# A change to a kernel

A Trainium2 kernel in raw Bass. Each change is traced through the code before it is run; then its result is given, and at the end why.

## The inputs

From the reference program:

~~~python
kernel_name = 'mk_gnn_preln_d1_gnn_r8_fece94'
_drawn_inputs = setup_inputs
def setup_inputs(seed: int=0):
    np.random.seed(seed)
    _w = jnp.asarray
    def _rec_inputs():
        import jax
        import jax.numpy as jnp
        _gk = jax.random.key(seed)
        x = -6.415e-05 + 1 * jax.random.normal(jax.random.fold_in(_gk, 1), (1250, 1024), jnp.float32)
        _s = jax.random.randint(jax.random.fold_in(_gk, 2), (20000,), 0, 1250, jnp.int32)
        _d = jax.random.randint(jax.random.fold_in(_gk, 3), (20000,), 0, 1250, jnp.int32)
        _loop = jnp.arange(1250, dtype=jnp.int32)
        src = jnp.concatenate([_s, _d, _loop])
        dst = jnp.concatenate([_d, _s, _loop])
        _o = jnp.argsort(dst, stable=True)
        src = src[_o]
        dst = dst[_o]
        return (x, src, dst)
    x, src, dst = _rec_inputs()
    def _L0_gnn_setup():
        import jax, jax.numpy as jnp
        import numpy as np
        N_NODES = 1250
        N_EDGES = 10000
        D = 1024
        def _sage_sum(h, src, dst, Ws, Wn, b):
            h_neigh = jax.ops.segment_sum(h[src], dst, num_segments=N_NODES)
            return h @ Ws + h_neigh @ Wn + b
        key = jax.random.key(seed)
        ks = jax.random.split(key, 8)
        s = 1.0 / np.sqrt(D)
        x = jax.random.normal(ks[0], (N_NODES, D), dtype=jnp.float32)
        edge_index = jax.random.randint(ks[1], (2, N_EDGES), 0, N_NODES, dtype=jnp.int32)
        Ws1 = jax.random.normal(ks[2], (D, D), dtype=jnp.float32) * s
        Wn1 = jax.random.normal(ks[3], (D, D), dtype=jnp.float32) * s
        b1 = jnp.zeros((D,), dtype=jnp.float32)
        Ws2 = jax.random.normal(ks[4], (D, D), dtype=jnp.float32) * s
        Wn2 = jax.random.normal(ks[5], (D, D), dtype=jnp.float32) * s
        b2 = jnp.zeros((D,), dtype=jnp.float32)
        return {'x': x, 'edge_index': edge_index, 'Ws1': Ws1, 'Wn1': Wn1, 'b1': b1, 'Ws2': Ws2, 'Wn2': Wn2, 'b2': b2}
    _L0_gnn_all = _L0_gnn_setup()
    _L0_gnn_in = {k: v for k, v in _L0_gnn_all.items() if k in ('Ws1', 'Wn1', 'b1', 'Ws2', 'Wn2', 'b2')}
    del _L0_gnn_all
    return {'x': x, 'src': src, 'dst': dst, 'L0_gnn_Ws1': _L0_gnn_in['Ws1'], 'L0_gnn_Wn1': _L0_gnn_in['Wn1'], 'L0_gnn_b1': _L0_gnn_in['b1'], 'L0_gnn_Ws2': _L0_gnn_in['Ws2'], 'L0_gnn_Wn2': _L0_gnn_in['Wn2'], 'L0_gnn_b2': _L0_gnn_in['b2']}
def setup_inputs(seed=0):
    import zlib
    import numpy as np
    out = dict(_drawn_inputs(seed))
    spreads = {'L0_gnn_b1': (0.0, 0.8), 'L0_gnn_b2': (0.0, 0.8)}
    factors = {}
    for name, (base, spread) in spreads.items():
        noise = np.random.default_rng([zlib.crc32(name.encode()), seed]).standard_normal(out[name].shape)
        drawn = base * np.exp(spread * noise) if base else spread * noise
        out[name] = jnp.asarray(drawn.astype(out[name].dtype))
    for name, factor in factors.items():
        out[name] = (out[name] * factor).astype(out[name].dtype)
    return out
~~~

## The kernel

This version passes the check below. Parts that the changes do not touch are left out, as marked.

~~~python
import concourse.bass as bass
from concourse import mybir
from contextlib import ExitStack
F32 = mybir.dt.float32
F32R = mybir.dt.float32r
F16 = mybir.dt.float16
I32 = mybir.dt.int32
ALU = mybir.AluOpType
ACT = mybir.ActivationFunctionType
P = 128
N = 1250
D = 1024
E = 41250
KF = D // P
NT = -(-N // P)
LAST = N - (NT - 1) * P
NPAD = NT * P
HALF = D // 2
HI, LO = 0, 1
PRODUCTS = ((HI, HI), (HI, LO), (LO, HI))
CH = ((0, 416), (416, 416), (832, 418))
WIN = 16
NW = NPAD // WIN
WPT = P // WIN
ROW = 5
ROWX = 16
EROWS = E // ROW
SAMPLE = 3
EP = 125
EPP = E // EP
RPP = EPP // ROW
NSAMP = RPP // SAMPLE
KEY = WIN + 2
ANY = 8
NCOL = NT * WIN
GROUP = 3
NG = -(-NW // GROUP)
HOT = 4
NS = NW // 2
SPW = WPT // 2
SLAB_LAG = 6
EPS = 1e-5
EARLY = 8
LEAD, SPAN = 0, 80
LO_LAG = 8
HOT_AHEAD = 3
KB = KF // 2
MB = NT // 2
ROWS2 = MB * P
LEFT = {1: ((0, 0), (1, 1), ALU.add), 2: ((1, 0), (1, 1), ALU.add), 3: ((0, 0),), 4: ((1, 1),),
        5: ((0, 0), (0, 1), ALU.add), 6: ((1, 0), (0, 0), ALU.subtract), 7: ((0, 1), (1, 1), ALU.subtract)}
RIGHT = {1: ((0, 0), (1, 1), ALU.add), 2: ((0, 0),), 3: ((0, 1), (1, 1), ALU.subtract), 4: ((1, 0), (0, 0), ALU.subtract),
         5: ((1, 1),), 6: ((0, 0), (0, 1), ALU.add), 7: ((1, 0), (1, 1), ALU.add)}
TARGETS = {1: ((0, 0, ALU.add), (1, 1, ALU.add)), 2: ((1, 0, ALU.add), (1, 1, ALU.subtract)),
           3: ((0, 1, ALU.add), (1, 1, ALU.add)), 4: ((0, 0, ALU.add), (1, 0, ALU.add)),
           5: ((0, 0, ALU.subtract), (0, 1, ALU.add)), 6: ((1, 1, ALU.add),), 7: ((0, 0, ALU.add),)}
SEQUENCE = (("s", 3), ("s", 6), ("y", 7), ("s", 7), ("y", 4), ("s", 4), ("y", 1), ("s", 1), ("y", 5), ("s", 5),
            ("y", 2), ("s", 2), ("y", 3), ("y", 6))
STEPS = len(SEQUENCE) * KB
PARTIALS = len(SEQUENCE) * MB
BANKS2 = (6, 7, 0, 1, 2, 3, 4, 5)
PREP = 5
QUARTERS = ((0, 0), (1, 1), (0, 1), (1, 0))
SUMS = (1, 3, 6, 4, 7)
BATCHES = tuple((what, k) for what in ("s", "y") for k in range(KB))
NSUMS = len(BATCHES) * len(SUMS)
PARTS = 2 * (KF - 1) - 1
LOAD_AT = 2
def new_left(p):
    return p == 0 or SEQUENCE[p - 1][1] != SEQUENCE[p][1]
def left_number(p, k):
    return sum(new_left(q) for q in range(p)) * KB - (not new_left(p)) * KB + k
def left_is_sum(p):
    return len(LEFT[SEQUENCE[p][1]]) == 3
def right_is_sum(p):
    return len(RIGHT[SEQUENCE[p][1]]) == 3
def left_sums(p):
    return sum(KB for q in range(p + 1) if new_left(q) and left_is_sum(q))
def right_sums(n):
    return sum(right_is_sum(q // KB) for q in range(n))
def sum_of(n):
    what, m = SEQUENCE[n // KB]
    return BATCHES.index((what, n % KB)) * len(SUMS) + SUMS.index(m)
def prepared(part):
    return [i for i in range(NSUMS) if 1 + i * PARTS // NSUMS == part]
def evictions():
    seen = set()
    for p, (what, m) in enumerate(SEQUENCE):
        blocks = [(what, row, col) for row, col, _ in TARGETS[m]]
        for i in range(MB):
            for row, col, op in TARGETS[m]:
                yield p, i, row, col, op, "ACT" if what == "y" and (what, row, col) not in seen else "DVE"
        seen.update(blocks)
def evicted(engine, g):
    return sum(e[5] == engine and e[0] * MB + e[1] <= g for e in evictions())
def writes_of(what, row, col, i):
    seen, found = {"ACT": 0, "DVE": 0}, []
    for p, j, r, c, _, engine in evictions():
        seen[engine] += 1
        if (SEQUENCE[p][0], r, c, j) == (what, row, col, i):
            found.append((p, engine, seen[engine]))
    return found
def up(size):
    return -(-size // 32) * 32
def rows_of(t):
    return LAST if t == NT - 1 else P
def group_of(w):
    return w // GROUP
def last_of_group(w):
    return w % GROUP == GROUP - 1 or w == NW - 1
def slab_sequence():
    for i in (*range(EARLY, NT - 2), (NT - 2, NT - 1), (NT, NT + 1), *range(NT + 2, 2 * NT - 2)):
        tiles = i if isinstance(i, tuple) else (i,)
        yield from (("y1", tile, k) for k in range(KF) for tile in tiles)
    a, b = 2 * NT - 2, 2 * NT - 1
    yield from (("y1", i, k) for i in (a, b) for k in (5, 6))
    yield from (("y1", i, k) for i in (a, b) for k in (7, 0, 1, 2, 3, 4))
def first_slab(i):
    return 5 if i >= 2 * NT - 2 else 0
def last_slab(i):
    return 4 if i >= 2 * NT - 2 else KF - 1
def stage1_order():
    order, w = [], 0
    for n, slab in enumerate(slab_sequence()):
        order.append(slab)
        while w < NW and LEAD + (group_of(w) + 1) * GROUP * SPAN // NW <= n:
            order.append(("count", w))
            w += 1
    return order[:-12] + [("check",)] + order[-12:]
def y1_ends():
    events = stage1_order()
    return {max(p for p, e in enumerate(events) if e[:2] == ("y1", i)): i for i in range(EARLY, 2 * NT)}
def sync_order():
    ends = y1_ends()
    yield ("windows", EARLY - 1)
    for p, event in enumerate(stage1_order()):
        if event[:2] == ("y1", NT - 1):
            yield ("slab", event[2])
            if event[2] == 2:
                yield ("windows", EARLY)
        if event == ("y1", 2 * NT - 1, 6):
            yield ("w_st", 0)
        if p in ends and ends[p] == NT - 1:
            yield ("windows", EARLY + 1)
def scalar_order():
    ends = y1_ends()
    slabs = [p for p, event in enumerate(stage1_order()) if event[:2] == ("y1", NT - 1)]
    for p, event in enumerate(stage1_order()):
        if p in ends:
            yield ("y1", ends[p])
        if event[0] == "count" and last_of_group(event[1]):
            yield ("count", group_of(event[1]))
        if p - SLAB_LAG in slabs:
            yield ("slab", slabs.index(p - SLAB_LAG))
def vector_order():
    yield from (("hot", u) for u in range(HOT_AHEAD))
    slabs = [p for p, event in enumerate(stage1_order()) if event[:2] == ("y1", NT - 1)]
    for p, event in enumerate(stage1_order()):
        if event[0] == "count" and event[1] % 2 == 0 and event[1] // 2 + HOT_AHEAD < NS:
            yield ("hot", event[1] // 2 + HOT_AHEAD)
        if p - LO_LAG in slabs:
            yield ("slab", slabs.index(p - LO_LAG))
def gnn_kernel(nc, x, src, dst, ws1, wn1, b1, ws2, wn2, b2, out):
    edge_rows = nc.dram_tensor("edge_rows", (EROWS + P + 3, ROWX), F16, kind="Internal").ap()
    y1_dram = nc.dram_tensor("y1_dram", (N, D), F32, kind="Internal").ap()
    sums_dram = nc.dram_tensor("sums_dram", (NSUMS, P, 2, HALF), F32, kind="Internal").ap()
    ctx = ExitStack()
    with ctx:
        base = up(nc.sbuf_base)
        def at(name, shape, dt, offset):
            return nc.alloc_sbuf_tensor_at(name, shape, dt, offset=base + offset)
        def sem(name):
            return ctx.enter_context(nc.semaphore(name))
# ... lines 174 to 176 left out
        HT = at("HT", [P, 2, KF, NPAD], F32R, 0)
        AT = at("AT", [P, NT, NPAD], F32R, AT0)
        xin = at("xin", [P, NT, D], F32, AT0)
        hbuf = at("hbuf", [P, 2, D], F32, AT0 + NT * D * 4)
        W = at("W", [P, KF, 2, HALF], F32R, W0)
# ... lines 182 to 185 left out
        HOT_END = o
        iota_m = at("iota_m", [P, P, 2], F16, o); o += up(P * 2 * 2)
        iota_n = at("iota_n", [P, NCOL, 2], F16, o); o += up(NCOL * 2 * 2)
        window_edges = at("window_edges", [P, NW, ROWX], F16, o); o += up(NW * ROWX * 2)
        pair_m = at("pair_m", [P, NS, ROW, 2], F16, o); o += up(NS * ROW * 2 * 2)
        pair_key = at("pair_key", [P, NS, ROW, 2], F16, o); o += up(NS * ROW * 2 * 2)
        win_start = at("win_start", [P, NW], F16, o); o += up(NW * 2)
        row_f = at("row_f", [1, NW], F32, o); o += up(NW * 4)
        row_i = at("row_i", [1, NW], I32, o); o += up(NW * 4)
        ident = at("ident", [P, P], F32, o); o += up(P * 4)
        edge_f16 = at("edge_f16", [EP, RPP, ROWX], F16, o); o += up(RPP * ROWX * 2)
        edge_ints = at("edge_ints", [EP, 2, EPP], I32, o); o += up(2 * EPP * 4)
        src_parts = at("src_parts", [EP, 2, EPP], I32, o); o += up(2 * EPP * 4)
        samples = at("samples", [EP, NSAMP, NW], F16, o); o += up(NSAMP * NW * 2)
        pad_row = at("pad_row", [P, ROWX], F16, o); o += up(ROWX * 2)
        assert o <= W0, o - W0
        any_cols = at("any_cols", [P, NT, P], F32, R0)
        o = R0 + NT * P * 4
        edges = at("edges", [EP, RPP, 3, ROW], F32, o); o += up(EPP * 3 * 4)
        any_m = at("any_m", [P, 2, P], F16, o); o += up(2 * P * 2)
# ... lines 206 to 242 left out
        minus_half = at("minus_half", [P, 1], F32, o); o += 32
        flag_f = at("flag_f", [P, 1], F32, o); o += 32
        flag = at("flag", [1, 1], I32, o); o += 32
        assert base + o <= nc.sbuf_usable_end, (base + o, nc.sbuf_usable_end)
        PS = ctx.enter_context(nc.psum_tensor("PS", [P, 8, 512], F32))
        PSF = PS[:, :, :].rearrange("p b n -> p (b n)")
        edges_in = sem("edges_in"); consts_in = sem("consts_in"); b2_in = sem("b2_in")
        x_in_t = [sem(f"x_in_{t}") for t in range(NT)]; x_in_first = sem("x_in_first")
        setup = sem("setup"); pool_self = sem("pool_self"); dve_self = sem("dve_self"); act_self = sem("act_self")
        src_split = sem("src_split"); edges_cast = sem("edges_cast"); rows_saved = sem("rows_saved")
        sampled = sem("sampled"); counted = sem("counted"); row_found = sem("row_found")
        windows_in = [sem(f"windows_in_{a}") for a in range(NT)]
        clipped = sem("clipped"); rebased = sem("rebased")
        warm = sem("warm"); var_ready = sem("var_ready"); norm_self = sem("norm_self"); norm_ready = sem("norm_ready")
        h_ready = sem("h_ready"); h_turned = sem("h_turned"); ht_hi = sem("ht_hi"); ht_lo = sem("ht_lo")
        w_raw = [sem(f"w_raw_{k}") for k in range(KF)]
        w_hi = sem("w_hi"); w_lo = sem("w_lo"); w_used = sem("w_used")
        iotas = sem("iotas"); hot_ready = sem("hot_ready"); hot_free = sem("hot_free"); counts_saved = sem("counts_saved")
# ... lines 261 to 276 left out
        COUNT_BANKS = (4, 5)
        ACH = ((0, 4), (4, 4), (8, 2))
        CHBANK = ((0, 1, 2), (3, 4, 5))
        def h1_block(row, col, k):
            return h1T[:, col * KB + k, row * ROWS2:(row + 1) * ROWS2]
        def result(what, row, col, i):
            return (s2 if what == "s" else y2)[:, row * MB + i, col * HALF:(col + 1) * HALF]
        def wait_step(engine, n):
            p, k = divmod(n, KB)
            if k == KB - 1:
                engine.wait_ge(tile_done, (p + 1) * MB)
            else:
                engine.wait_ge(step_done, p * (KB - 1) + k + 1)
        block = ctx.enter_context(nc.Block())
        @block.sync
        def _(sp):
            def slab_used(k):
                if k == KF - 1:
                    sp.wait_ge(y1_done, NT)
                else:
                    sp.wait_ge(w_used, k + 1)
            def load_w(m, half, k):
                sp.dma_start(W_raw[:, k, LO, :],
                             m[k * P:(k + 1) * P, half * HALF:(half + 1) * HALF]).then_inc(w_raw[k], 16)
            def load_x_tile(t):
                r = rows_of(t)
                sp.dma_start(xin[:r, t, :], x[t * P:t * P + r, :]).then_inc(x_in_t[t], 16)
            sp.dma_start(xin[:, 0, 0:HALF], x[0:P, 0:HALF]).then_inc(x_in_first, 16)
            sp.dma_start(xin[:, 0, HALF:D], x[0:P, HALF:D]).then_inc(x_in_t[0], 16)
            load_w(wn1, 0, 0)
            load_w(wn1, 0, 1)
            load_x_tile(1)
            for k in range(2, KF):
                load_w(wn1, 0, k)
            sp.dma_start(edge_ints[:, 0, :], src.rearrange("(p e) -> p e", p=EP)).then_inc(edges_in, 16)
            sp.dma_start(edge_ints[:, 1, :], dst.rearrange("(p e) -> p e", p=EP)).then_inc(edges_in, 16)
            for t in range(2, NT):
                load_x_tile(t)
            with nc.allow_non_contiguous_dma("4 KB bias as a column for each feature tile"):
                sp.dma_start(b1_sb[:, :], b1.rearrange("(k p) -> p k", p=P)).then_inc(consts_in, 16)
            sp.wait_ge(setup, 2)
            sp.dma_start(edge_rows[EROWS:EROWS + P, :], pad_row[:, :]).then_inc(rows_saved, 16)
            sp.wait_ge(edges_cast, 3)
            sp.dma_start(edge_rows[0:EROWS, :].rearrange("(p r) c -> p (r c)", p=EP),
                         edge_f16[:, :, :].rearrange("p r c -> p (r c)")).then_inc(rows_saved, 16)
            def load_windows(a):
                _, rows = nc.values_load_multi_w_load_instructions(
                    row_i[0:1, a * WPT:(a + 1) * WPT], engines=(mybir.EngineType.SP,), min_val=0, max_val=EROWS,
                    skip_runtime_bounds_check_because="a count of sampled edges times 3, less 3 and at least 0: at most EROWS - 3")
                for j in range(WPT):
                    sp.dma_start(window_edges[:, a * WPT + j, :],
                                 edge_rows[bass.ds(rows[j], P), :]).then_inc(windows_in[a], 16)
            sp.wait_ge(rows_saved, 32)
            sp.wait_ge(row_found, 1)
            for a in range(EARLY - 1):
                load_windows(a)
            def load_w_st():
                sp.dma_start(W_st_raw[:, LO, :, :], ws1[:, 0:P].rearrange("(k p) c -> p k c", p=P)).then_inc(wst_in, 16)
# ... lines 335 to 345 left out
            with sp.If(redo != 0):
                sp.wait_ge(counts_saved, NG)
                for t in range(NT):
                    sp.wait_ge(g_saved, t + 1)
                    sp.dma_start(AT[:, :, t * P:(t + 1) * P].bitcast(F32), any_cols[:, :, :]).then_inc(g_written, 16)
            def quarter(what, row, col, k, to):
                return sp.dma_start(to, (ws2 if what == "s" else wn2)[row * HALF + k * P:row * HALF + (k + 1) * P,
                                                                      col * HALF:(col + 1) * HALF])
            def load_quarters(batch):
                what, k = BATCHES[batch]
                sp.wait_ge(prep_summed, batch * len(SUMS))
                for q, (row, col) in enumerate(QUARTERS):
                    quarter(what, row, col, k, quarters[:, q, :]).then_inc(quarter_in[q], 16)
            def store_sums(part):
                for i in prepared(part):
                    sp.wait_ge(prep_lo, i + 1)
                    sp.dma_start(sums_dram[i, :, :, :], prep[:, i % PREP, :, :].bitcast(F32)).then_inc(prep_stored[i % PREP], 16)
                    batch, q = divmod(i, len(SUMS))
                    if q == LOAD_AT and batch + 1 < len(BATCHES):
                        load_quarters(batch + 1)
# ... lines 366 to 368 left out
            def load_right(n):
                if n >= KB:
                    wait_step(sp, n - KB)
                elif n == KB - 1:
                    sp.wait_ge(h1_done, KF)
                if right_is_sum(n // KB):
                    sp.dma_start(right[:, KB - 1 - n % KB, :, :].bitcast(F32), sums_dram[sum_of(n), :, :, :]).then_inc(right_in[n % KB], 16)
                else:
                    what, m = SEQUENCE[n // KB]
                    quarter(what, *RIGHT[m][0], n % KB, right_sum[:, KB - 1 - n % KB, LO, :]).then_inc(right_in[n % KB], 16)
            def load_x(half, t):
                r = rows_of(t)
                sp.dma_start(s2[:r, t, half * HALF:(half + 1) * HALF],
                             x[t * P:t * P + r, half * HALF:(half + 1) * HALF]).then_inc(x2_in[half], 16)
# ... lines 383 to 387 left out
            for half in (1, 0):
                sp.dma_start(b2_sb[:, half, :], b2[half * HALF:(half + 1) * HALF].partition_broadcast(P)).then_inc(b2_in, 16)
            for t in range(NT):
                load_x(1, t)
# ... lines 392 to 400 left out
                    sp.dma_start(out[t * P:t * P + r, half * HALF:(half + 1) * HALF],
                                 s2[:r, t, half * HALF:(half + 1) * HALF]).then_inc(out_saved, 16)
            sp.wait_ge(out_saved, 2 * NT * 16)
        @block.gpsimd
        def _(pool):
            nc.gpsimd.memset(unused[:, 5:6], 0.0).then_inc(warm, 1)
            nc.gpsimd.memset(minus_half[:, :], -0.5).then_inc(pool_self, 1)
            nc.gpsimd.memset(pad_row[:, :], -1.0).then_inc(setup, 1)
            nc.gpsimd.memset(edge_f16[:, :, 3 * ROW:ROWX], 0.0).then_inc(setup, 1)
            nc.gpsimd.iota(win_start[:, :], pattern=[[WIN, NW]], base=0, channel_multiplier=0,
                           allow_small_or_imprecise_dtypes=True).then_inc(setup, 1)
            nc.gpsimd.memset(unused[:, 0:1], 0.0).then_inc(hot_free, 2 * HOT)
            nc.gpsimd.memset(unused[:, 2:3], 0.0).then_inc(y1_freed, Y1_BANKS)
            nc.gpsimd.memset(unused[:, 3:4], 0.0).then_inc(h1_freed, 3 + 1)
            nc.gpsimd.memset(ident[:, :], 0.0).then_inc(pool_self, 1)
            pool.wait_ge(pool_self, 2)
            nc.gpsimd.affine_select(out=ident[:, :], in_=ident[:, :], compare_op=ALU.not_equal, fill=1.0,
                                    base=0, pattern=[[-1, P]], channel_multiplier=1).then_inc(setup, 1)
            nc.gpsimd.memset(ones_f16[:, :], 1.0).then_inc(setup, 1)
            nc.gpsimd.memset(ones[:, :], 1.0).then_inc(setup, 1)
            def w_low(n, k):
                pool.wait_ge(w_hi, n + 1)
                nc.gpsimd.tensor_tensor(W[:, k, LO, :], W_raw[:, k, LO, :], W[:, k, HI, :].bitcast(F32),
                                        ALU.subtract).then_inc(w_lo, 1)
            def scale_and_bias(t):
                r, m = rows_of(t), mv[:rows_of(t), t % 2, :]
                pool.wait_ge(var_ready, t + 1)
                if t >= 2:
                    pool.wait_ge(h_ready, t - 1)
                nc.gpsimd.tensor_tensor(norm[:r, t % 2, 1:2], m[:, 1:2], minus_half[:r, :], ALU.pow).then_inc(norm_self, 1)
                pool.wait_ge(norm_self, t + 1)
                nc.gpsimd.tensor_tensor(norm[:r, t % 2, 0:1], m[:, 0:1], norm[:r, t % 2, 1:2], ALU.mult).then_inc(norm_ready, 1)
            scale_and_bias(0)
            w_low(0, 0)
# ... lines 435 to 443 left out
                if t == 4:
                    nc.gpsimd.iota(iota_m[:, :, :], pattern=[[1, P], [0, 2]], base=0, channel_multiplier=0,
                                   allow_small_or_imprecise_dtypes=True).then_inc(iotas, 1)
                if t == 5:
                    nc.gpsimd.iota(iota_n[:, :, :], pattern=[[KEY, NT], [1, WIN], [0, 2]], base=0, channel_multiplier=0,
                                   allow_small_or_imprecise_dtypes=True).then_inc(iotas, 1)
            for a in range(NT):
                pool.wait_ge(windows_in[a], WPT * 16)
                rows = window_edges[:, a * WPT:(a + 1) * WPT, :]
                place = rows[:, :, 2 * ROW:3 * ROW]
                def in_pairs(field):
                    return rows[:, :, field * ROW:(field + 1) * ROW].rearrange("p (u e) i -> p u e i", e=2)
                def pairs(tile):
                    return tile[:, a * SPW:(a + 1) * SPW, :, :].rearrange("p u i e -> p u e i")
                nc.gpsimd.tensor_copy(pairs(pair_m), in_pairs(0))
                nc.gpsimd.tensor_tensor(place, place, win_start[:, a * WPT:(a + 1) * WPT].unsqueeze(2).to_broadcast([P, WPT, ROW]),
                                        ALU.subtract).then_inc(clipped, 1)
                pool.wait_ge(clipped, 2 * a + 1)
                nc.gpsimd.tensor_scalar(place, place, -1.0, float(WIN), ALU.max, ALU.min).then_inc(clipped, 1)
                pool.wait_ge(clipped, 2 * a + 2)
                nc.gpsimd.tensor_tensor(pairs(pair_key), in_pairs(1), in_pairs(2), ALU.add).then_inc(rebased, 1)
            def prepare_sum(i):
                batch, (a, b, op) = i // len(SUMS), RIGHT[SUMS[i % len(SUMS)]]
                for block_ in (a, b):
                    pool.wait_ge(quarter_in[QUARTERS.index(block_)], 16 * (batch + 1))
                if i >= PREP:
                    pool.wait_ge(prep_stored[i % PREP], 16 * (i // PREP))
                nc.gpsimd.tensor_tensor(prep_sum[:, i % PREP, LO, :], quarters[:, QUARTERS.index(a), :],
                                        quarters[:, QUARTERS.index(b), :], op).then_inc(prep_summed, 1)
            def prepare_low(i):
                pool.wait_ge(prep_hi, i + 1)
                nc.gpsimd.tensor_tensor(prep[:, i % PREP, LO, :], prep_sum[:, i % PREP, LO, :], prep[:, i % PREP, HI, :].bitcast(F32),
                                        ALU.subtract).then_inc(prep_lo, 1)
            pool.wait_ge(y1_done, 2 * NT)
            for i in range(NSUMS):
                prepare_sum(i)
                if i >= 2:
                    prepare_low(i - 2)
            for i in range(NSUMS - 2, NSUMS):
                prepare_low(i)
            pool.wait_ge(h1_done, 1)
            nc.gpsimd.memset(h1T[:, :, N:NPAD], 0.0).then_inc(h1_padded, 1)
            def add_bias(t):
                r = rows_of(t)
                pool.wait_ge(b2_in, 32)
                pool.wait_ge(x2_in[0], 16 * NT)
                nc.gpsimd.tensor_tensor(s2[:r, t, 0:HALF], s2[:r, t, 0:HALF], b2_sb[:r, 0, :],
                                        ALU.add).then_inc(x2_biased[0], 1)
            pool.wait_ge(h1_padded, 1)
            for n in range(STEPS):
                (p, k), m = divmod(n, KB), SEQUENCE[n // KB][1]
                if new_left(p) and left_is_sum(p):
                    wait_step(pool, n - KB)
                    a, b, op = LEFT[m]
                    pool.wait_ge(h1_freed, 1 + 3 + 3 * (KB if a[1] == b[1] == 0 else KF))
                    nc.gpsimd.tensor_tensor(left_sum[:, k, LO, :], h1_block(*a, k), h1_block(*b, k), op).then_inc(left_summed, 1)
                if 3 * KB <= n < 3 * KB + NT:
                    add_bias(n - 3 * KB)
        @block.scalar
        def _(act):
            def w_high(n, k):
                act.wait_ge(w_raw[k], 16 * (n // KF + 1))
                nc.scalar.activation(W[:, k, HI, :], W_raw[:, k, LO, :], ACT.Copy).then_inc(w_hi, 1)
            def save_y1(i):
                (half, t), r = divmod(i, NT), rows_of(i % NT)
                act.wait_ge(y1_done, i + 1)
                if i >= 2:
                    act.wait_ge(y1_saved[i % 2], 16 * (i // 2))
                nc.scalar.activation(y1_out[:r, i % 2, :], PS[:r, BR1 + i % Y1_BANKS, :], ACT.Copy).then_inc(y1_freed, 1)
                act.wait_ge(y1_freed, Y1_BANKS + i + 1)
                act.dma_start(y1_dram[t * P:t * P + r, half * HALF:(half + 1) * HALF],
                              y1_out[:r, i % 2, :]).then_inc(y1_saved[i % 2], 16)
            def transposed_high(t):
                r, b = rows_of(t), 2 * (t % 2)
                act.wait_ge(h_turned, t + 1)
                nc.scalar.activation(HT[:, HI, :, t * P:t * P + r],
                                     PSF[:, b * 512:b * 512 + D].rearrange("p (k c) -> p k c", k=KF)[:, :, 0:r],
                                     ACT.Copy).then_inc(ht_hi, 1)
            def normalize(t):
                r = rows_of(t)
                act.wait_ge(norm_ready, t + 1)
                if t >= 2:
                    act.wait_ge(h_turned, t - 1)
                nc.scalar.activation(hbuf[:r, t % 2, :], xin[:r, t, :], ACT.Relu, bias=norm[:r, t % 2, 0:1],
                                     scale=norm[:r, t % 2, 1:2]).then_inc(h_ready, 1)
# ... lines 529 to 548 left out
            def load_w_st(j):
                act.wait_ge(wst_used, j)
                act.dma_start(W_st_raw[:, LO, :, :],
                              ws1[:, j * P:(j + 1) * P].rearrange("(k p) c -> p k c", p=P)).then_inc(wst_in, 16)
            def load_y_st(j):
                if j:
                    act.wait_ge(h1_done, j)
                else:
                    act.wait_ge(y1_saved[0], NT * 16)
                    act.wait_ge(y1_saved[1], NT * 16)
                act.dma_start(y_st_raw[:, LO, 0:NT - 1, :],
                              y1_dram[0:(NT - 1) * P, j * P:(j + 1) * P].rearrange("(s p) c -> p s c", p=P)).then_inc(yst_in, 16)
                act.dma_start(y_st_raw[:LAST, LO, NT - 1, :],
                              y1_dram[(NT - 1) * P:N, j * P:(j + 1) * P]).then_inc(yst_in, 16)
            def w_st_high(j):
                act.wait_ge(wst_in, 16 * j + 16)
                nc.scalar.activation(W_st[:, HI, :, :], W_st_raw[:, LO, :, :], ACT.Copy).then_inc(wst_hi, 1)
            def save_counts(g):
                n = min(GROUP, NW - g * GROUP)
                act.wait_ge(hot_free, 2 * HOT + g * GROUP + n)
                nc.scalar.activation(
                    AT[:, :, g * GROUP * WIN:(g * GROUP + n) * WIN].rearrange("p c (w d) -> p c w d", w=n),
                    PS[:, COUNT_BANKS[g % 2], 0:n * NCOL].rearrange("p (w c d) -> p c w d", w=n, c=NT),
                    ACT.Copy, accum_out=degree[:, g:g + 1]).then_inc(counts_saved, 1)
# ... lines 573 to 590 left out
            def y_st_high(j):
                act.wait_ge(yst_in, 32 * j + 32)
                nc.scalar.activation(y_st[:, HI, 0:NT - 1, :], y_st_raw[:, LO, 0:NT - 1, :], ACT.Copy).then_inc(yst_hi, 1)
                nc.scalar.activation(y_st[:LAST, HI, NT - 1, :], y_st_raw[:LAST, LO, NT - 1, :], ACT.Copy).then_inc(yst_hi, 1)
            def h1_save(j, parity):
                act.wait_ge(h1_done, j + 1)
                for c, (o_, w_) in enumerate(CH):
                    nc.scalar.activation(h1T[:, bass.ds(j, 1), o_:o_ + w_], PS[:, CHBANK[parity][c], 0:w_].unsqueeze(1),
                                         ACT.Identity, bias=b1_sb[:, bass.ds(j, 1)]).then_inc(h1_freed, 1)
# ... lines 600 to 602 left out
            def prepare_high(part):
                for i in prepared(part):
                    act.wait_ge(prep_summed, i + 1)
                    nc.scalar.activation(prep[:, i % PREP, HI, :], prep_sum[:, i % PREP, LO, :], ACT.Copy).then_inc(prep_hi, 1)
# ... lines 607 to 614 left out
            def evict(p, tiles):
                for q, i, row, col, _, engine in evictions():
                    if q == p and i in tiles and engine == "ACT":
                        g = p * MB + i
                        act.wait_ge(tile_done, g + 1)
                        if (row, col) == (1, 1):
                            act.wait_ge(x2_biased[0], NT)
                        nc.scalar.activation(result("y", row, col, i), PS[:, BANKS2[g % 8], :], ACT.Copy).then_inc(act_evicted, 1)
            def y2_split_high(half, t):
                r = rows_of(t)
                act.wait_ge(left_summed, left_sums(10 if half == 0 else len(SEQUENCE) - 1))
                act.wait_ge(dve_evicted, writes_of("y", t // MB, half, t % MB)[-1][2])
                nc.scalar.activation(y2_high[:r, 1 - half, t, :], y2[:r, t, half * HALF:(half + 1) * HALF],
                                     ACT.Copy).then_inc(y2_hi, 1)
# ... lines 629 to 658 left out
        def _(dve):
            count = [0]
            def chain(ins):
                ins.then_inc(dve_self, 1)
                count[0] += 1
                dve.wait_ge(dve_self, count[0])
            def statistics(t):
                r = rows_of(t)
                if t == 0:
                    dve.wait_ge(x_in_first, 16)
                    nc.vector.bn_stats(stats[:r, t % 2, 0, :], xin[:r, t, 0:HALF])
                dve.wait_ge(x_in_t[t], 16)
                if t >= 2:
                    dve.wait_ge(norm_ready, t - 1)
                if t:
                    nc.vector.bn_stats(stats[:r, t % 2, 0, :], xin[:r, t, 0:HALF])
                chain(nc.vector.bn_stats(stats[:r, t % 2, 1, :], xin[:r, t, HALF:D]))
                chain(nc.vector.bn_aggr(mv[:r, t % 2, :], stats[:r, t % 2, :, :].rearrange("p a b -> p (a b)")))
                nc.vector.tensor_scalar(mv[:r, t % 2, 1:2], mv[:r, t % 2, 1:2], EPS, None, ALU.add)
                nc.vector.tensor_scalar(mv[:r, t % 2, 0:1], mv[:r, t % 2, 0:1], -1.0, None, ALU.mult).then_inc(var_ready, 1)
            def low_of_h(t):
                r, b = rows_of(t), 2 * (t % 2)
                dve.wait_ge(ht_hi, t + 1)
                nc.vector.tensor_tensor(
                    HT[:, LO, :, t * P:t * P + r],
                    PSF[:, b * 512:b * 512 + D].rearrange("p (k c) -> p k c", k=KF)[:, :, 0:r],
                    HT[:, HI, :, t * P:t * P + r].bitcast(F32), ALU.subtract).then_inc(ht_lo, 1)
            def cast_edges():
                dve.wait_ge(edges_in, 32)
                nc.vector.tensor_scalar(src_parts[:, 0, :], edge_ints[:, 0, :], P - 1, None, ALU.bitwise_and).then_inc(src_split, 1)
                nc.vector.tensor_scalar(src_parts[:, 1, :], edge_ints[:, 0, :], P.bit_length() - 1, None,
                                        ALU.logical_shift_right).then_inc(src_split, 1)
                def column(part):
                    return edge_f16[:, :, part * ROW:(part + 1) * ROW]
                nc.vector.tensor_copy(column(2), edge_ints[:, 1, :].rearrange("p (r c) -> p r c", c=ROW)).then_inc(edges_cast, 1)
                dve.wait_ge(src_split, 1)
                nc.vector.tensor_copy(column(0), src_parts[:, 0, :].rearrange("p (r c) -> p r c", c=ROW)).then_inc(edges_cast, 1)
                dve.wait_ge(src_split, 2)
                nc.vector.tensor_scalar(column(1), src_parts[:, 1, :].rearrange("p (r c) -> p r c", c=ROW), float(KEY), None,
                                        ALU.mult).then_inc(edges_cast, 1)
            def sample_edges():
                dve.wait_ge(edges_cast, 1)
                dve.wait_ge(setup, 3)
                first = edge_f16[:, :, 2 * ROW:2 * ROW + 1].rearrange("p (q s) o -> p q (s o)", s=SAMPLE)[:, :, 0:1]
                nc.vector.tensor_tensor(samples[:, :, :], win_start[:EP, :].unsqueeze(1).to_broadcast([EP, NSAMP, NW]),
                                        first.to_broadcast([EP, NSAMP, NW]), ALU.is_gt).then_inc(sampled, 1)
            def find_rows():
                dve.wait_ge(counted, 1)
                chain(nc.vector.tensor_scalar(row_f[:, :], PS[0:1, 5, 0:NW], float(SAMPLE), float(-SAMPLE), ALU.mult, ALU.add))
                chain(nc.vector.tensor_scalar(row_f[:, :], row_f[:, :], 0.0, None, ALU.max))
                nc.vector.tensor_copy(row_i[:, :], row_f[:, :]).then_inc(row_found, 1)
            statistics(0)
            statistics(1)
            low_of_h(0)
            statistics(2)
            cast_edges()
            low_of_h(1)
            sample_edges()
            for t in range(3, NT):
                statistics(t)
                low_of_h(t - 1)
                if t == 3:
                    find_rows()
            low_of_h(NT - 1)
            dve.wait_ge(iotas, 2)
            def one_hots(u):
                dve.wait_ge(rebased, u // SPW + 1)
                dve.wait_ge(hot_free, 2 * u + 2)
                nc.vector.tensor_tensor(hot_m[:, u % HOT, :, :, :], iota_m[:, :, :].unsqueeze(1).to_broadcast([P, ROW, P, 2]),
                                        pair_m[:, u, :, :].unsqueeze(2).to_broadcast([P, ROW, P, 2]), ALU.is_equal)
                nc.vector.tensor_tensor(hot_n[:, u % HOT, :, :, :], iota_n[:, :, :].unsqueeze(1).to_broadcast([P, ROW, NCOL, 2]),
                                        pair_key[:, u, :, :].unsqueeze(2).to_broadcast([P, ROW, NCOL, 2]),
                                        ALU.is_equal).then_inc(hot_ready, 1)
            def w_low(n, k):
                dve.wait_ge(w_hi, n + 1)
                nc.vector.tensor_tensor(W[:, k, LO, :], W_raw[:, k, LO, :], W[:, k, HI, :].bitcast(F32),
                                        ALU.subtract).then_inc(w_lo, 1)
# ... lines 736 to 742 left out
            dve.wait_ge(counts_saved, NG)
            nc.vector.reduce_sum(check[:, 0:1], degree[:, :], axis=mybir.AxisListType.X).then_inc(check_ready, 1)
            dve.wait_ge(check_summed, 1)
            chain(nc.vector.tensor_scalar(flag_f[0:1, 0:1], PS[0:1, 0, 0:1], float(E), None, ALU.not_equal))
# ... lines 747 to 749 left out
            with dve.If(redo != 0):
                nc.vector.tensor_copy(edges[:, :, :, :].rearrange("p r a c -> p r (a c)"), edge_f16[:, :, 0:3 * ROW])
                for c in range(NT):
                    nc.vector.tensor_scalar(any_iota[:, c, :], iota_m[:, :, 0], float(c * ANY * KEY), None, ALU.add).then_inc(g_self, 1)
                nc.vector.memset(zeros[:, :], 0.0).then_inc(g_free, 2)
                dve.wait_ge(g_self, NT)
                for t in range(NT):
                    if t:
                        dve.wait_ge(g_ready, t * EPP)
                    nc.vector.tensor_scalar(any_key[:, :, :], edges[:, :, 2, :], float(-t * P), -1.0, ALU.add, ALU.max).then_inc(g_self, 1)
                    dve.wait_ge(g_self, NT + 3 * t + 1)
                    nc.vector.tensor_scalar(any_key[:, :, :], any_key[:, :, :], float(P), None, ALU.min).then_inc(g_self, 1)
                    dve.wait_ge(g_self, NT + 3 * t + 2)
                    nc.vector.scalar_tensor_tensor(any_key[:, :, :], edges[:, :, 1, :], float(ANY), any_key[:, :, :],
                                                   ALU.mult, ALU.add).then_inc(g_self, 1)
                    dve.wait_ge(g_self, NT + 3 * t + 3)
                    with dve.Fori(0, RPP // 2) as pair:
                        for q in range(2 * ROW):
                            odd, i = divmod(q, ROW)
                            dve.wait_ge(g_free, pair * (2 * ROW) + (t * EPP + q + 1))
                            nc.vector.tensor_scalar(any_m[:EP, q % 2, :], iota_m[:EP, :, 0],
                                                    edges[:, bass.ds(pair * 2 + odd, 1), 0, i], None, ALU.is_equal)
                            nc.vector.tensor_scalar(any_n[:EP, q % 2, :], any_iota[:EP, :, :].rearrange("p c d -> p (c d)"),
                                                    any_key[:, bass.ds(pair * 2 + odd, 1), i], None, ALU.is_equal).then_inc(g_ready, 1)
            for j in range(KF):
                dve.wait_ge(wst_hi, j + 1)
# ... lines 776 to 782 left out
            def add_bias(t):
                r = rows_of(t)
                dve.wait_ge(b2_in, 32)
                dve.wait_ge(x2_in[1], 16 * NT)
                nc.vector.tensor_tensor(s2[:r, t, HALF:D], s2[:r, t, HALF:D], b2_sb[:r, 1, :], ALU.add).then_inc(x2_biased[1], 1)
# ... lines 788 to 804 left out
            def y2_split_low(half, t):
                r, c = rows_of(t), slice(half * HALF, (half + 1) * HALF)
                dve.wait_ge(y2_hi, half * NT + t + 1)
                nc.vector.tensor_tensor(y2_low[:r, t, c], y2[:r, t, c], y2_high[:r, 1 - half, t, :].bitcast(F32),
                                        ALU.subtract).then_inc(y2_lo, 1)
# ... lines 810 to 841 left out
            def count_window(w):
                g, col, (u, e) = group_of(w), w % GROUP * NCOL, divmod(w, 2)
                pe.wait_ge(hot_ready, u + 1)
                if w % GROUP == 0 and g >= 2:
                    pe.wait_ge(counts_saved, g - 1)
                for i in range(ROW):
                    ins = nc.tensor.matmul(PS[:, COUNT_BANKS[g % 2], col:col + NCOL], hot_m[:, u % HOT, i, :, e],
                                           hot_n[:, u % HOT, i, :, e], start=i == 0, stop=i == ROW - 1)
                ins.then_inc(hot_free, 1)
            def slab_products(bank, t, k, first, last):
                r = rows_of(t)
                for m, (a, b) in enumerate(PRODUCTS):
                    ins = nc.tensor.matmul(PS[:r, bank, :], HT[:, a, k, t * P:t * P + r], W[:, k, b, :],
                                           start=first and m == 0, stop=last and m == 2)
                return ins
            def y1_products(i, k, first, last):
                (half, t), bank = divmod(i, NT), BR1 + i % Y1_BANKS
                if first:
                    pe.wait_ge(y1_freed, i + 1)
                    pe.wait_ge(ht_lo, t + 1)
                if t == 0:
                    pe.wait_ge(w_lo, half * KF + k + 1)
                ins = slab_products(bank, t, k, first, last)
                if last:
                    ins.then_inc(y1_done, 1)
                elif t == NT - 1:
                    ins.then_inc(w_used, 1)
            pe.wait_ge(setup, 6)
            def transposes(t):
                r = rows_of(t)
                pe.wait_ge(h_ready, t + 1)
                if t >= 2:
                    pe.wait_ge(ht_lo, t - 1)
                for k in range(KF):
                    c = 2 * (t % 2) * 512 + k * P
                    last = nc.tensor.transpose(PSF[:, c:c + r], hbuf[:r, t % 2, k * P:(k + 1) * P], ident[:r, :r])
                last.then_inc(h_turned, 1)
# ... lines 879 to 943 left out
            def bank_free(g):
                if g < 8:
                    if g >= 2:
                        pe.wait_ge(h1_freed, 1 + 3 + 3 * (KF if BANKS2[g] > 2 else KF - 1))
                elif g - 8 < PARTIALS:
                    pe.wait_ge(act_evicted, evicted("ACT", g - 8))
                    pe.wait_ge(dve_evicted, evicted("DVE", g - 8))
                else:
                    pe.wait_ge(out_ready, g - 8 - PARTIALS + 1)
# ... lines 953 to 992 left out
def kernel(x, src, dst, L0_gnn_Ws1, L0_gnn_Wn1, L0_gnn_b1, L0_gnn_Ws2, L0_gnn_Wn2, L0_gnn_b2):
# ... lines 994 to 998 left out
    for name, a in (("x", x), ("src", src), ("dst", dst), ("ws1", L0_gnn_Ws1), ("wn1", L0_gnn_Wn1), ("b1", L0_gnn_b1),
# ... lines 1000 to 1002 left out
        args.append(nc.dram_tensor(name + "_in", a.shape, mybir.dt.from_np(a.dtype), kind="ExternalInput").ap())
    args.append(nc.dram_tensor("out_0", (N, D), F32, kind="ExternalOutput").ap())
# ... lines 1005 to 1008 left out
~~~

## The check

Each version is built for the chip and then run in the instruction-level simulator with its race detector on. The run must end, and the outputs must be finite and agree with the reference within bounds. A version can fail by a data race, a semaphore race, a deadlock, NaN or inf, wrong values, a read of memory that it has not written, or a refusal by the build. The simulator fills memory that was never written with NaN and refuses most reads of bytes that still belong to an earlier tile.

## Change 1, to the kernel above

~~~diff
--- before.py
+++ after.py
@@ -19,25 +19,28 @@
 HI, LO = 0, 1
 PRODUCTS = ((HI, HI), (HI, LO), (LO, HI))
 CH = ((0, 416), (416, 416), (832, 418))
-WIN = 16
-NW = NPAD // WIN
-WPT = P // WIN
-ROW = 5
+WIN = 12
+NW = 2 * -(-N // (2 * WIN))
+FETCH = 10
+NFETCH = -(-NW // FETCH)
+ROW = 4
 ROWX = 16
-EROWS = E // ROW
 SAMPLE = 3
-EP = 125
-EPP = E // EP
-RPP = EPP // ROW
+EP = 123
+RPP = 84
+EPP = RPP * ROW
+TAIL = E - (EP - 1) * EPP
+EROWS = EP * RPP
+NOWHERE = 2047
 NSAMP = RPP // SAMPLE
 KEY = WIN + 2
-ANY = 8
+ANY = 10
 NCOL = NT * WIN
-GROUP = 3
+GROUP = 4
 NG = -(-NW // GROUP)
-HOT = 4
+HOT = 5
 NS = NW // 2
-SPW = WPT // 2
+SPF = FETCH // 2
 SLAB_LAG = 6
 EPS = 1e-5
 EARLY = 8
@@ -106,6 +109,8 @@
     return LAST if t == NT - 1 else P
 def group_of(w):
     return w // GROUP
+def fetched(a):
+    return range(a * FETCH, min((a + 1) * FETCH, NW))
 def last_of_group(w):
     return w % GROUP == GROUP - 1 or w == NW - 1
 def slab_sequence():
@@ -132,16 +137,13 @@
     return {max(p for p, e in enumerate(events) if e[:2] == ("y1", i)): i for i in range(EARLY, 2 * NT)}
 def sync_order():
     ends = y1_ends()
-    yield ("windows", EARLY - 1)
     for p, event in enumerate(stage1_order()):
         if event[:2] == ("y1", NT - 1):
             yield ("slab", event[2])
-            if event[2] == 2:
-                yield ("windows", EARLY)
         if event == ("y1", 2 * NT - 1, 6):
             yield ("w_st", 0)
         if p in ends and ends[p] == NT - 1:
-            yield ("windows", EARLY + 1)
+            yield from (("windows", a) for a in range(EARLY - 1, NFETCH))
 def scalar_order():
     ends = y1_ends()
     slabs = [p for p, event in enumerate(stage1_order()) if event[:2] == ("y1", NT - 1)]
@@ -195,8 +197,8 @@
         ident = at("ident", [P, P], F32, o); o += up(P * 4)
         edge_f16 = at("edge_f16", [EP, RPP, ROWX], F16, o); o += up(RPP * ROWX * 2)
         edge_ints = at("edge_ints", [EP, 2, EPP], I32, o); o += up(2 * EPP * 4)
-        src_parts = at("src_parts", [EP, 2, EPP], I32, o); o += up(2 * EPP * 4)
-        samples = at("samples", [EP, NSAMP, NW], F16, o); o += up(NSAMP * NW * 2)
+        src_parts = at("src_parts", [EP, 2, EPP], I32, o)
+        samples = at("samples", [EP, NSAMP, NW], F16, o); o += up(max(NSAMP * NW * 2, 2 * EPP * 4))
         pad_row = at("pad_row", [P, ROWX], F16, o); o += up(ROWX * 2)
         assert o <= W0, o - W0
         any_cols = at("any_cols", [P, NT, P], F32, R0)
@@ -246,12 +248,12 @@
         assert base + o <= nc.sbuf_usable_end, (base + o, nc.sbuf_usable_end)
         PS = ctx.enter_context(nc.psum_tensor("PS", [P, 8, 512], F32))
         PSF = PS[:, :, :].rearrange("p b n -> p (b n)")
-        edges_in = sem("edges_in"); consts_in = sem("consts_in"); b2_in = sem("b2_in")
+        edges_padded = sem("edges_padded"); edges_in = sem("edges_in"); consts_in = sem("consts_in"); b2_in = sem("b2_in")
         x_in_t = [sem(f"x_in_{t}") for t in range(NT)]; x_in_first = sem("x_in_first")
         setup = sem("setup"); pool_self = sem("pool_self"); dve_self = sem("dve_self"); act_self = sem("act_self")
         src_split = sem("src_split"); edges_cast = sem("edges_cast"); rows_saved = sem("rows_saved")
         sampled = sem("sampled"); counted = sem("counted"); row_found = sem("row_found")
-        windows_in = [sem(f"windows_in_{a}") for a in range(NT)]
+        windows_in = [sem(f"windows_in_{a}") for a in range(NFETCH)]
         clipped = sem("clipped"); rebased = sem("rebased")
         warm = sem("warm"); var_ready = sem("var_ready"); norm_self = sem("norm_self"); norm_ready = sem("norm_ready")
         h_ready = sem("h_ready"); h_turned = sem("h_turned"); ht_hi = sem("ht_hi"); ht_lo = sem("ht_lo")
@@ -308,8 +310,12 @@
             load_x_tile(1)
             for k in range(2, KF):
                 load_w(wn1, 0, k)
-            sp.dma_start(edge_ints[:, 0, :], src.rearrange("(p e) -> p e", p=EP)).then_inc(edges_in, 16)
-            sp.dma_start(edge_ints[:, 1, :], dst.rearrange("(p e) -> p e", p=EP)).then_inc(edges_in, 16)
+            sp.wait_ge(edges_padded, 1)
+            for part, ends in enumerate((src, dst)):
+                sp.dma_start(edge_ints[0:EP - 1, part, :],
+                             ends[0:(EP - 1) * EPP].rearrange("(p e) -> p e", p=EP - 1)).then_inc(edges_in, 16)
+                sp.dma_start(edge_ints[EP - 1:EP, part, 0:TAIL],
+                             ends[(EP - 1) * EPP:E].rearrange("(p e) -> p e", p=1)).then_inc(edges_in, 16)
             for t in range(2, NT):
                 load_x_tile(t)
             with nc.allow_non_contiguous_dma("4 KB bias as a column for each feature tile"):
@@ -321,11 +327,10 @@
                          edge_f16[:, :, :].rearrange("p r c -> p (r c)")).then_inc(rows_saved, 16)
             def load_windows(a):
                 _, rows = nc.values_load_multi_w_load_instructions(
-                    row_i[0:1, a * WPT:(a + 1) * WPT], engines=(mybir.EngineType.SP,), min_val=0, max_val=EROWS,
+                    row_i[0:1, fetched(a)[0]:fetched(a)[-1] + 1], engines=(mybir.EngineType.SP,), min_val=0, max_val=EROWS,
                     skip_runtime_bounds_check_because="a count of sampled edges times 3, less 3 and at least 0: at most EROWS - 3")
-                for j in range(WPT):
-                    sp.dma_start(window_edges[:, a * WPT + j, :],
-                                 edge_rows[bass.ds(rows[j], P), :]).then_inc(windows_in[a], 16)
+                for w, row in zip(fetched(a), rows):
+                    sp.dma_start(window_edges[:, w, :], edge_rows[bass.ds(row, P), :]).then_inc(windows_in[a], 16)
             sp.wait_ge(rows_saved, 32)
             sp.wait_ge(row_found, 1)
             for a in range(EARLY - 1):
@@ -447,16 +452,17 @@
                 if t == 5:
                     nc.gpsimd.iota(iota_n[:, :, :], pattern=[[KEY, NT], [1, WIN], [0, 2]], base=0, channel_multiplier=0,
                                    allow_small_or_imprecise_dtypes=True).then_inc(iotas, 1)
-            for a in range(NT):
-                pool.wait_ge(windows_in[a], WPT * 16)
-                rows = window_edges[:, a * WPT:(a + 1) * WPT, :]
+            for a in range(NFETCH):
+                pool.wait_ge(windows_in[a], len(fetched(a)) * 16)
+                these = slice(fetched(a)[0], fetched(a)[-1] + 1)
+                rows = window_edges[:, these, :]
                 place = rows[:, :, 2 * ROW:3 * ROW]
                 def in_pairs(field):
                     return rows[:, :, field * ROW:(field + 1) * ROW].rearrange("p (u e) i -> p u e i", e=2)
                 def pairs(tile):
-                    return tile[:, a * SPW:(a + 1) * SPW, :, :].rearrange("p u i e -> p u e i")
+                    return tile[:, these.start // 2:these.stop // 2, :, :].rearrange("p u i e -> p u e i")
                 nc.gpsimd.tensor_copy(pairs(pair_m), in_pairs(0))
-                nc.gpsimd.tensor_tensor(place, place, win_start[:, a * WPT:(a + 1) * WPT].unsqueeze(2).to_broadcast([P, WPT, ROW]),
+                nc.gpsimd.tensor_tensor(place, place, win_start[:, these].unsqueeze(2).to_broadcast([P, len(fetched(a)), ROW]),
                                         ALU.subtract).then_inc(clipped, 1)
                 pool.wait_ge(clipped, 2 * a + 1)
                 nc.gpsimd.tensor_scalar(place, place, -1.0, float(WIN), ALU.max, ALU.min).then_inc(clipped, 1)
@@ -684,7 +690,7 @@
                     PSF[:, b * 512:b * 512 + D].rearrange("p (k c) -> p k c", k=KF)[:, :, 0:r],
                     HT[:, HI, :, t * P:t * P + r].bitcast(F32), ALU.subtract).then_inc(ht_lo, 1)
             def cast_edges():
-                dve.wait_ge(edges_in, 32)
+                dve.wait_ge(edges_in, 64)
                 nc.vector.tensor_scalar(src_parts[:, 0, :], edge_ints[:, 0, :], P - 1, None, ALU.bitwise_and).then_inc(src_split, 1)
                 nc.vector.tensor_scalar(src_parts[:, 1, :], edge_ints[:, 0, :], P.bit_length() - 1, None,
                                         ALU.logical_shift_right).then_inc(src_split, 1)
@@ -697,7 +703,7 @@
                 nc.vector.tensor_scalar(column(1), src_parts[:, 1, :].rearrange("p (r c) -> p r c", c=ROW), float(KEY), None,
                                         ALU.mult).then_inc(edges_cast, 1)
             def sample_edges():
-                dve.wait_ge(edges_cast, 1)
+                dve.wait_ge(edges_cast, 3)
                 dve.wait_ge(setup, 3)
                 first = edge_f16[:, :, 2 * ROW:2 * ROW + 1].rearrange("p (q s) o -> p q (s o)", s=SAMPLE)[:, :, 0:1]
                 nc.vector.tensor_tensor(samples[:, :, :], win_start[:EP, :].unsqueeze(1).to_broadcast([EP, NSAMP, NW]),
@@ -707,6 +713,7 @@
                 chain(nc.vector.tensor_scalar(row_f[:, :], PS[0:1, 5, 0:NW], float(SAMPLE), float(-SAMPLE), ALU.mult, ALU.add))
                 chain(nc.vector.tensor_scalar(row_f[:, :], row_f[:, :], 0.0, None, ALU.max))
                 nc.vector.tensor_copy(row_i[:, :], row_f[:, :]).then_inc(row_found, 1)
+            nc.vector.memset(edge_ints[96:EP, :, TAIL:EPP], NOWHERE).then_inc(edges_padded, 1)
             statistics(0)
             statistics(1)
             low_of_h(0)
@@ -722,7 +729,7 @@
             low_of_h(NT - 1)
             dve.wait_ge(iotas, 2)
             def one_hots(u):
-                dve.wait_ge(rebased, u // SPW + 1)
+                dve.wait_ge(rebased, u // SPF + 1)
                 dve.wait_ge(hot_free, 2 * u + 2)
                 nc.vector.tensor_tensor(hot_m[:, u % HOT, :, :, :], iota_m[:, :, :].unsqueeze(1).to_broadcast([P, ROW, P, 2]),
                                         pair_m[:, u, :, :].unsqueeze(2).to_broadcast([P, ROW, P, 2]), ALU.is_equal)
~~~

### Trace

1. Hunks in order.
 - Constants: WIN 12, NW 2·53 = 106, FETCH 10, NFETCH 11, ROW 4, EP 123, RPP 84, EPP 336, TAIL 41250 − 40992 = 258, EROWS 10332, NSAMP 28, KEY 14, ANY 10, NCOL 120, GROUP 4, NG 27, HOT 5, NS 53, SPF 5.
 - `fetched(a)`: new helper.
 - `sync_order`: fetches 7..10 all move to the end of y1 tile 9.
 - `samples` now starts at the offset of `src_parts`.
 - Semaphores: `edges_padded` added, 11 `windows_in`.
 - SP edge load: four DMAs behind `edges_padded`.
 - `load_windows` and the Pool loop use `fetched(a)`.
 - DVE: `edges_in` 64, `edges_cast` 3, a new memset, `rebased` by SPF.

2. Padding of `edge_ints`. The memset `edge_ints[96:EP, :, TAIL:EPP]` covers partitions 96..122, columns 258..335, an int32 fill starting on a quadrant boundary. Do the DMAs into partitions 96..121 race with it? SP runs `sp.wait_ge(edges_padded, 1)` before any of them, and the increment rides on the memset itself. Partition 122 receives columns 0..257 only, disjoint from the fill. 122·336 = 40992 and 41250 − 40992 = 258, so both source shapes fit. All four DMAs add 16, and DVE waits for the full 64, so no partial count is consumed. The DVE read of partition 122's fill is ordered through SP's wait and `edges_in`. The memset is the first DVE instruction after the helper definitions, with no wait ahead of it, so SP's wait is met.

3. Does the filler 2047 produce counts? Its low part is 127, its high part 15, and 15·14 = 210, while `iota_n` tops out at 9·14 + 11 = 137. Its place clips to at most 12. No match. 2047 is exact in f16. For ordinary edges, place −1 gives 14c − 1, which is 13 of the block before, and place 12 gives 14c + 12; neither is in 0..11 of any block. Pad rows give key at most −2. The keys stay separate.

4. `samples` over `src_parts`. Bytes: `src_parts` 2·336·4 = 2688, `samples` 28·106·2 = 5936, and `o` advances by the larger. Can sampling overwrite `src_parts` before it is read? The readers are column(0) and column(1), each incrementing `edges_cast`; three increments exist in all, and `sample_edges` now waits for 3. Both reads have completed. The Trainium skill's VectorE page warns that adjacency on that engine does not make a hazard safe, and this wait is the semaphore it asks for.

5. Space before W0. `hot_m` 5·4·128·2·2 = 10240, as before by its printed indexing; `hot_n` 9600 against 12800, −3200. `iota_n` −160, `window_edges` +832, the pairs +128, `win_start` +64, `row_f` and `row_i` +256, `edge_f16` +576, `edge_ints` +32, `src_parts` with `samples` −224. Net about −1696, so the assert only gets looser. The later area sees `edges` grow by about 64 bytes; its total is in left-out lines.

6. DRAM rows. 123·84 = 10332 rows are stored, then 128 pad rows to 10460. Samples number 123·28 = 3444, so the largest start is 3·3444 − 3 = 10329 and the read ends at 10457. Inside written rows. RPP is a multiple of SAMPLE, so `(q s)` with s=3 divides, and the sample spacing is uniform across partitions.
 A window holds 128·4 = 512 edges; 12 destinations average 396 with deviation near 20, plus at most about 12 leading edges. The margin is about five deviations, and a shortfall makes the degree sum differ from E and takes the `redo` branch. Its loop gives 42·8 = 336 = EPP trips, and KEY·ANY = 140 exceeds the 130 clipped positions.

7. Fetches. a=0 takes windows 0..9, a=5 takes 50..59, a=10 takes 100..105. The Pool slices of `pair_m` are 0:5, 25:30, 50:53, each an even number of windows. Waits are 160 for full fetches and 96 for the last, matching the issued DMAs. `one_hots(52)` waits for `rebased` 11, the final value. Each fetch has its own semaphore.

8. HOT ring. `one_hots(u)` waits for 2u+2; the initial value is 10 and pair u−5 completes at 10 + 2(u−4) = 2u + 2. Slot u%5 is free then. u=0 needs 2, u=5 needs 12, u=52 needs 106: all agree.

9. Count banks. Four windows of 120 columns make 480 of 512, in one bank. Group 26 has windows 104 and 105: `save_counts(26)` waits for 10 + 104 + 2 = 116, the total. `save_counts` writes AT to column 1272; it no longer writes columns 1272..1279. Does anything read them? CH ends at 1250, which is the span the h1 outputs use; `feature_tile` is partly left out.

10. Delayed fetches: can SP's new order close a cycle? Windows 7 on follow slab 7, whose `slab_used` waits for `y1_done` 10, reached at slab n=15 of the PE order. Groups fall due at (g+1)·320//106 = 3, 6, 9, 12, 15. Before slab 15 only groups 0..3, windows 0..15, are counted, needing pairs up to 7, fetch 1. DVE runs three pairs ahead, to about pair 10, fetch 2. Fetches 0..6 are issued beforehand, so PE reaches slab 15 without 7..10. Pool stalls on `windows_in[7]`, but its weight splits for half 0 precede the loop.

11. DVE and ACT order for half 1. Slab 7 of tile 9 sits at event 15 + 16 = 31, so DVE splits it at 39. The hot at event 39 is for window 20, pair 13, needing `hot_free` 28, meaning 18 windows, counted by event 33. PE first needs `w_lo` 9 at slab 16, event 36; DVE's slab 0 is at event 9, behind pairs 3 and 4 only. Later slabs keep the same lead. ACT's split of slab 7 is at event 37, behind the save ending at event 35. No cycle.

12. End of the schedule: the last group falls due at 27·320//106 = 81 of 96 slabs, the same 81 as before, so the check still comes after every count, ahead of the last 12 events.

13. No fault followed from any step. The riskiest new access is `samples` written over `src_parts`, closed by `dve.wait_ge(edges_cast, 3)`; next is the deferred fetch, closed by the groups due before slab 15. What remains open is placement in left-out lines that use HOT_END. The forecast is a pass.

Verdict before the run: it passes the check (chance of passing: 84 in 100).

### Result

The version passed the check. It also gave the right result on a Trainium2 chip.

## Why change 1 passed

A near version failed with a data race:

~~~text
RaceCondition: Serialization hazard (Pool instruction with Q7 core 6 writing SBUF partitions 96-111 then Pool instruction with Q7 core 0 writing SBUF partitions 96-111): the earlier instruction is Pool instruction #5 and engine Pool is only synchronized with Pool instructions through #4 when the current instruction issues; two Q7 cores both reading, or both writing, the same 16 SBUF partitions at the same time can corrupt data and hang the Pool engine (seen on trn2 hardware). Make the Pool engine wait for the earlier instruction's completion before it issues the current one.
Earlier instruction:
[cut]
~~~

From that version to this one:

~~~diff
--- before.py
+++ after.py
@@ -410,5 +410,4 @@
         def _(pool):
             nc.gpsimd.memset(unused[:, 5:6], 0.0).then_inc(warm, 1)
-            nc.gpsimd.memset(edge_ints[96:EP, :, TAIL:EPP], NOWHERE).then_inc(edges_padded, 1)
             nc.gpsimd.memset(minus_half[:, :], -0.5).then_inc(pool_self, 1)
             nc.gpsimd.memset(pad_row[:, :], -1.0).then_inc(setup, 1)
@@ -715,4 +714,5 @@
                 chain(nc.vector.tensor_scalar(row_f[:, :], row_f[:, :], 0.0, None, ALU.max))
                 nc.vector.tensor_copy(row_i[:, :], row_f[:, :]).then_inc(row_found, 1)
+            nc.vector.memset(edge_ints[96:EP, :, TAIL:EPP], NOWHERE).then_inc(edges_padded, 1)
             statistics(0)
             statistics(1)
~~~

The easiest place to break was the filler for the ragged last partition, `edge_ints[96:EP, :, TAIL:EPP]`, because it starts at partition 96. In the near version Pool issued it right after `nc.gpsimd.memset(unused[:, 5:6], 0.0).then_inc(warm, 1)`, with no wait between them.

The rule comes from the message. A Pool operand's Q7 cores count from its start partition, so core 0 writes partitions 96-111 for the filler. Core 6 writes those same partitions for an instruction starting at 0. Two cores both reading, or both writing, one block need a completion wait or an explicit drain between the instructions. The later instruction is the filler; the earlier one, #5, is likely the `warm` memset. The Trainium skill's GPSIMD page agrees that consecutive Pool instructions are no barrier between cores.

The passing version issues `nc.vector.memset(edge_ints[96:EP, :, TAIL:EPP], NOWHERE).then_inc(edges_padded, 1)` on the vector engine, so no second Q7 core is involved. The printed Pool operands that remain start at partition 0, which gives every core the same block each time.

`sp.wait_ge(edges_padded, 1)` still orders the filler before the edge DMAs into partitions 96-121, and `dve.wait_ge(edges_in, 64)` orders the casts after them. This version passed the simulator and was right on the chip.

The trace in hindsight. The forecast was right. Step 2 decided the filler by its order against the DMAs. It did not consider the engine choice, which the near version shows to be the real danger.

Step 11 has one false phrase, "behind pairs 3 and 4 only". `vector_order` first yields pairs 0 to 2, so five pairs, 0 to 4, precede slab 0's split. Pair 4 needs `hot_free` 10, the initial 2·HOT, so the conclusion stands.

Step 4 cites its page too widely. That warning is about reading bytes just written, while `samples` over `src_parts` is a write over bytes still to be read. The wait for 3 orders it all the same.

Step 5 used left-out allocations of the hot buffers, step 9 left-out readers of AT, and step 10 left-out Pool lines before the loop. The pass settles those placement and order doubts for this input. The chance that a window overflows on other inputs was not run.

To carry over. When a change adds a Pool instruction on a partition slice that does not start at 0, check whether neighbouring Pool instructions put a different Q7 core on the same 16 partitions, both reading or both writing, without a completion wait or an explicit drain; the same slice on the vector engine does not meet this hazard, but still needs its order against the DMAs.
